# Diff attention: SP queue order per turn, and the step and PSUM columns of the head-output transpose

A Trainium2 kernel in raw Bass, reviewed for correctness before it was run.

## The reference

~~~python
import numpy as np
import jax
import jax.numpy as jnp
def _softmax(x, axis=-1):
    return jax.nn.softmax(x, axis=axis)
def _gelu(x):
    return jax.nn.gelu(x, approximate=True)
def _silu(x):
    return jax.nn.silu(x)
def _sigmoid(x):
    return jax.nn.sigmoid(x)
def _layernorm(x, axis=-1, eps=1e-05):
    m = jnp.mean(x, axis=axis, keepdims=True)
    v = jnp.var(x, axis=axis, keepdims=True)
    return (x - m) / jnp.sqrt(v + eps)
def _scatter_add(tgt, idx, src, axis=0):
    return tgt.at[idx].add(src)
def _segment_sum(src, seg, n):
    return jax.ops.segment_sum(src, seg, n)
kernel_name = 'mk_macaron_d2_jaxref_r8_fcd4b0'
def setup_inputs(seed: int=0):
    np.random.seed(seed)
    _w = jnp.asarray
    def _L0_attn_setup():
        import jax, jax.numpy as jnp
        import numpy as np
        import math
        D_MODEL = 128
        N_HEADS = 16
        HEAD_DIM = D_MODEL // N_HEADS
        LAMBDA_INIT = 0.8 - 0.6 * math.exp(-0.3 * 0)
        EPS = 1e-06
        def _rope_cache(seq_len, head_dim, dtype):
            half = head_dim // 2
            inv_freq = 1.0 / 10000.0 ** (jnp.arange(half, dtype=jnp.float32) / max(half, 1))
            ang = jnp.arange(seq_len, dtype=jnp.float32)[:, None] * inv_freq[None, :]
            return (jnp.cos(ang).astype(dtype)[None, None], jnp.sin(ang).astype(dtype)[None, None])
        def _apply_rope(x, cos, sin):
            half = x.shape[-1] // 2
            x1, x2 = (x[..., :half], x[..., half:])
            return jnp.concatenate([x1 * cos - x2 * sin, x1 * sin + x2 * cos], axis=-1)
        key = jax.random.key(seed)
        ks = jax.random.split(key, 16)
        B, S, D = (2, 256, D_MODEL)
        s = 0.02
        return {'x': jax.random.normal(ks[0], (B, S, D), jnp.float32), 'Wq': jax.random.normal(ks[1], (2 * D, D), jnp.float32) * s, 'bq': jnp.zeros((2 * D,), jnp.float32), 'Wk': jax.random.normal(ks[2], (2 * D, D), jnp.float32) * s, 'bk': jnp.zeros((2 * D,), jnp.float32), 'Wv': jax.random.normal(ks[3], (D, D), jnp.float32) * s, 'bv': jnp.zeros((D,), jnp.float32), 'Wo': jax.random.normal(ks[4], (D, D), jnp.float32) * s, 'bo': jnp.zeros((D,), jnp.float32), 'head_norm_w': jnp.ones((N_HEADS, HEAD_DIM), jnp.float32), 'lq1': jax.random.normal(ks[5], (N_HEADS, HEAD_DIM), jnp.float32) * 0.1, 'lk1': jax.random.normal(ks[6], (N_HEADS, HEAD_DIM), jnp.float32) * 0.1, 'lq2': jax.random.normal(ks[7], (N_HEADS, HEAD_DIM), jnp.float32) * 0.1, 'lk2': jax.random.normal(ks[8], (N_HEADS, HEAD_DIM), jnp.float32) * 0.1}
    _L0_attn_in = _L0_attn_setup()
    def _L0_ffn_setup():
        import jax, jax.numpy as jnp
        import numpy as np
        D, H, E, K, S = (128, 256, 8, 2, 1)
        B, L = (4, 256)
        key = jax.random.key(seed)
        ks = jax.random.split(key, 9)
        std = 0.02
        return {'x': jax.random.normal(ks[0], (B, L, D), dtype=jnp.float32), 'router_w': jax.random.normal(ks[1], (E, D), dtype=jnp.float32) * std, 'experts_bias': jnp.zeros((E,), dtype=jnp.float32), 'w1': jax.random.normal(ks[2], (E, D, H), dtype=jnp.float32) * std, 'w3': jax.random.normal(ks[3], (E, D, H), dtype=jnp.float32) * std, 'w2': jax.random.normal(ks[4], (E, H, D), dtype=jnp.float32) * std, 'sw1': jax.random.normal(ks[5], (S, D, H), dtype=jnp.float32) * std, 'sw3': jax.random.normal(ks[6], (S, D, H), dtype=jnp.float32) * std, 'sw2': jax.random.normal(ks[7], (S, H, D), dtype=jnp.float32) * std}
    _L0_ffn_in = _L0_ffn_setup()
    def _L1_attn_setup():
        import jax, jax.numpy as jnp
        import numpy as np
        B, T, D, H = (4, 256, 128, 16)
        E = D // H
        DH = D // 4
        key = jax.random.key(seed)
        ks = jax.random.split(key, 9)
        s = D ** (-0.5)
        return {'x': jax.random.normal(ks[0], (B, T, D), jnp.float32), 'q_w': jax.random.normal(ks[1], (D, D), jnp.float32) * s, 'k_w': jax.random.normal(ks[2], (D, D), jnp.float32) * s, 'v_w': jax.random.normal(ks[3], (D, D), jnp.float32) * s, 'o_w': jax.random.normal(ks[4], (D, D), jnp.float32) * s, 'cs_w1': jax.random.normal(ks[5], (DH, D), jnp.float32) * s, 'cs_b1': jnp.zeros((DH,), jnp.float32), 'cs_w2': jax.random.normal(ks[6], (H, DH), jnp.float32) * DH ** (-0.5), 'cs_b2': jnp.zeros((H,), jnp.float32), 'decay_params': jax.random.normal(ks[7], (H, E), jnp.float32) + 3.0}
    _L1_attn_in = _L1_attn_setup()
    def _L1_ffn_setup():
        import jax, jax.numpy as jnp
        import numpy as np
        B, S, H, F, G = (8, 256, 128, 512, 128)
        EPS = 1e-05
        def _dequant(q, scales, g):
            K, N = q.shape
            w = (q.astype(jnp.float32) - 128.0).reshape(K // g, g, N) * scales[:, None, :]
            return w.reshape(K, N)
        key = jax.random.key(seed)
        ks = jax.random.split(key, 8)
        x = jax.random.normal(ks[0], (B, S, H), dtype=jnp.float32)
        ln_gamma = jnp.ones((H,), jnp.float32)
        ln_beta = jnp.zeros((H,), jnp.float32)
        fc1_q = jax.random.randint(ks[1], (H, F), 0, 32, dtype=jnp.int32)
        fc2_q = jax.random.randint(ks[2], (F, H), 0, 32, dtype=jnp.int32)
        fc1_scales = jax.random.uniform(ks[3], (H // G, F), jnp.float32) * 0.02 + 0.001
        fc2_scales = jax.random.uniform(ks[4], (F // G, H), jnp.float32) * 0.02 + 0.001
        fc1_bias = jax.random.normal(ks[5], (F,), jnp.float32) * 0.02
        fc2_bias = jax.random.normal(ks[6], (H,), jnp.float32) * 0.02
        return {'x': x, 'ln_gamma': ln_gamma, 'ln_beta': ln_beta, 'fc1_q': fc1_q, 'fc1_scales': fc1_scales, 'fc1_bias': fc1_bias, 'fc2_q': fc2_q, 'fc2_scales': fc2_scales, 'fc2_bias': fc2_bias}
    _L1_ffn_in = _L1_ffn_setup()
    _d = {'L0_attn_x': _L0_attn_in['x'], 'L0_attn_Wq': _L0_attn_in['Wq'], 'L0_attn_bq': _L0_attn_in['bq'], 'L0_attn_Wk': _L0_attn_in['Wk'], 'L0_attn_bk': _L0_attn_in['bk'], 'L0_attn_Wv': _L0_attn_in['Wv'], 'L0_attn_bv': _L0_attn_in['bv'], 'L0_attn_Wo': _L0_attn_in['Wo'], 'L0_attn_bo': _L0_attn_in['bo'], 'L0_attn_head_norm_w': _L0_attn_in['head_norm_w'], 'L0_attn_lq1': _L0_attn_in['lq1'], 'L0_attn_lk1': _L0_attn_in['lk1'], 'L0_attn_lq2': _L0_attn_in['lq2'], 'L0_attn_lk2': _L0_attn_in['lk2'], 'L0_ffn_router_w': _L0_ffn_in['router_w'], 'L0_ffn_experts_bias': _L0_ffn_in['experts_bias'], 'L0_ffn_w1': _L0_ffn_in['w1'], 'L0_ffn_w3': _L0_ffn_in['w3'], 'L0_ffn_w2': _L0_ffn_in['w2'], 'L0_ffn_sw1': _L0_ffn_in['sw1'], 'L0_ffn_sw3': _L0_ffn_in['sw3'], 'L0_ffn_sw2': _L0_ffn_in['sw2'], 'L1_attn_q_w': _L1_attn_in['q_w'], 'L1_attn_k_w': _L1_attn_in['k_w'], 'L1_attn_v_w': _L1_attn_in['v_w'], 'L1_attn_o_w': _L1_attn_in['o_w'], 'L1_attn_cs_w1': _L1_attn_in['cs_w1'], 'L1_attn_cs_b1': _L1_attn_in['cs_b1'], 'L1_attn_cs_w2': _L1_attn_in['cs_w2'], 'L1_attn_cs_b2': _L1_attn_in['cs_b2'], 'L1_attn_decay_params': _L1_attn_in['decay_params'], 'L1_ffn_ln_gamma': _L1_ffn_in['ln_gamma'], 'L1_ffn_ln_beta': _L1_ffn_in['ln_beta'], 'L1_ffn_fc1_q': _L1_ffn_in['fc1_q'], 'L1_ffn_fc1_scales': _L1_ffn_in['fc1_scales'], 'L1_ffn_fc1_bias': _L1_ffn_in['fc1_bias'], 'L1_ffn_fc2_q': _L1_ffn_in['fc2_q'], 'L1_ffn_fc2_scales': _L1_ffn_in['fc2_scales'], 'L1_ffn_fc2_bias': _L1_ffn_in['fc2_bias']}
    _x0 = _d['L0_attn_x']
    _d['L0_attn_x'] = jax.random.normal(jax.random.fold_in(jax.random.key(seed), 1), (16, 256, 128), dtype=_x0.dtype)
    del _x0
    return _d
def reference(L0_attn_x, L0_attn_Wq, L0_attn_bq, L0_attn_Wk, L0_attn_bk, L0_attn_Wv, L0_attn_bv, L0_attn_Wo, L0_attn_bo, L0_attn_head_norm_w, L0_attn_lq1, L0_attn_lk1, L0_attn_lq2, L0_attn_lk2, L0_ffn_router_w, L0_ffn_experts_bias, L0_ffn_w1, L0_ffn_w3, L0_ffn_w2, L0_ffn_sw1, L0_ffn_sw3, L0_ffn_sw2, L1_attn_q_w, L1_attn_k_w, L1_attn_v_w, L1_attn_o_w, L1_attn_cs_w1, L1_attn_cs_b1, L1_attn_cs_w2, L1_attn_cs_b2, L1_attn_decay_params, L1_ffn_ln_gamma, L1_ffn_ln_beta, L1_ffn_fc1_q, L1_ffn_fc1_scales, L1_ffn_fc1_bias, L1_ffn_fc2_q, L1_ffn_fc2_scales, L1_ffn_fc2_bias):
    def _L0_attn_ref(x, Wq, bq, Wk, bk, Wv, bv, Wo, bo, head_norm_w, lq1, lk1, lq2, lk2):
        import jax, jax.numpy as jnp
        import numpy as np
        import math
        D_MODEL = 128
        N_HEADS = 16
        HEAD_DIM = D_MODEL // N_HEADS
        LAMBDA_INIT = 0.8 - 0.6 * math.exp(-0.3 * 0)
        EPS = 1e-06
        def _rope_cache(seq_len, head_dim, dtype):
            half = head_dim // 2
            inv_freq = 1.0 / 10000.0 ** (jnp.arange(half, dtype=jnp.float32) / max(half, 1))
            ang = jnp.arange(seq_len, dtype=jnp.float32)[:, None] * inv_freq[None, :]
            return (jnp.cos(ang).astype(dtype)[None, None], jnp.sin(ang).astype(dtype)[None, None])
        def _apply_rope(x, cos, sin):
            half = x.shape[-1] // 2
            x1, x2 = (x[..., :half], x[..., half:])
            return jnp.concatenate([x1 * cos - x2 * sin, x1 * sin + x2 * cos], axis=-1)
        B, S, D = x.shape
        H, hd = (N_HEADS, HEAD_DIM)
        dtype = x.dtype
        q = (x @ Wq.T + bq).reshape(B, S, H, 2 * hd).transpose(0, 2, 1, 3)
        k = (x @ Wk.T + bk).reshape(B, S, H, 2 * hd).transpose(0, 2, 1, 3)
        v = (x @ Wv.T + bv).reshape(B, S, H, hd).transpose(0, 2, 1, 3)
        q1, q2 = (q[..., :hd], q[..., hd:])
        k1, k2 = (k[..., :hd], k[..., hd:])
        cos, sin = _rope_cache(S, hd, dtype)
        q1, q2 = (_apply_rope(q1, cos, sin), _apply_rope(q2, cos, sin))
        k1, k2 = (_apply_rope(k1, cos, sin), _apply_rope(k2, cos, sin))
        scale = 1.0 / math.sqrt(hd)
        s1 = jnp.einsum('bhqd,bhkd->bhqk', q1, k1) * scale
        s2 = jnp.einsum('bhqd,bhkd->bhqk', q2, k2) * scale
        causal = jnp.triu(jnp.ones((S, S), bool), k=1)
        neg = jnp.finfo(dtype).min
        s1 = jnp.where(causal, neg, s1)
        s2 = jnp.where(causal, neg, s2)
        a1 = jax.nn.softmax(s1, axis=-1)
        a2 = jax.nn.softmax(s2, axis=-1)
        lam = LAMBDA_INIT + jnp.exp(jnp.sum(lq1 * lk1, -1)) - jnp.exp(jnp.sum(lq2 * lk2, -1))
        attn = a1 - lam.astype(dtype)[None, :, None, None] * a2
        out = jnp.einsum('bhqk,bhkd->bhqd', attn, v)
        rms = jnp.mean(out * out, axis=-1, keepdims=True)
        out = out * jax.lax.rsqrt(rms + EPS)
        out = out * head_norm_w[None, :, None, :]
        out = out * (1.0 - LAMBDA_INIT)
        out = out.transpose(0, 2, 1, 3).reshape(B, S, D)
        return out @ Wo.T + bo
    def _L0_ffn_ref(x, router_w, experts_bias, w1, w3, w2, sw1, sw3, sw2):
        import jax, jax.numpy as jnp
        import numpy as np
        D, H, E, K, S = (128, 256, 8, 2, 1)
        B, L = (4, 256)
        b, l, d = x.shape
        xf = x.reshape(-1, d)
        sg = jnp.einsum('td,sdh->tsh', xf, sw1)
        su = jnp.einsum('td,sdh->tsh', xf, sw3)
        shared_out = jnp.einsum('tsh,shd->td', jax.nn.silu(sg) * su, sw2)
        logits = xf @ router_w.T + experts_bias
        rw, sel = jax.lax.top_k(logits, K)
        rw = jax.nn.softmax(rw.astype(jnp.float32), axis=-1).astype(x.dtype)
        cw = (jax.nn.one_hot(sel, E, dtype=x.dtype) * rw[..., None]).sum(axis=1)
        g = jnp.einsum('td,edh->teh', xf, w1)
        u = jnp.einsum('td,edh->teh', xf, w3)
        eo = jax.nn.silu(g) * u
        moe_out = jnp.einsum('te,teh,ehd->td', cw, eo, w2)
        return (moe_out + shared_out).reshape(b, l, d)
    def _L1_attn_ref(x, q_w, k_w, v_w, o_w, cs_w1, cs_b1, cs_w2, cs_b2, decay_params):
        import jax, jax.numpy as jnp
        import numpy as np
        B, T, D, H = (4, 256, 128, 16)
        E = D // H
        DH = D // 4
        Bx, Tx, Dx = x.shape
        q = (x @ q_w.T).reshape(Bx, Tx, H, E)
        k = (x @ k_w.T).reshape(Bx, Tx, H, E)
        v = (x @ v_w.T).reshape(Bx, Tx, H, E)
        lc = jax.nn.sigmoid(jnp.tanh(x @ cs_w1.T + cs_b1) @ cs_w2.T + cs_b2)
        base = jax.nn.sigmoid(decay_params)[None, None]
        lam = jnp.clip(base * (1.0 + 0.2 * lc[..., None]), 0.0, 0.9995)
        def step(state, inp):
            qt, kt, vt, dt = inp
            state = state * dt[..., None] + kt[..., None] * vt[:, :, None, :]
            out_t = jnp.einsum('bhe,bhef->bhf', qt, state)
            return (state, out_t)
        init = jnp.zeros((Bx, H, E, E), x.dtype)
        xs = (jnp.swapaxes(q, 0, 1), jnp.swapaxes(k, 0, 1), jnp.swapaxes(v, 0, 1), jnp.swapaxes(lam, 0, 1))
        _, ys = jax.lax.scan(step, init, xs)
        y = jnp.swapaxes(ys, 0, 1).reshape(Bx, Tx, Dx)
        return y @ o_w.T
    def _L1_ffn_ref(x, ln_gamma, ln_beta, fc1_q, fc1_scales, fc1_bias, fc2_q, fc2_scales, fc2_bias):
        import jax, jax.numpy as jnp
        import numpy as np
        B, S, H, F, G = (8, 256, 128, 512, 128)
        EPS = 1e-05
        def _dequant(q, scales, g):
            K, N = q.shape
            w = (q.astype(jnp.float32) - 128.0).reshape(K // g, g, N) * scales[:, None, :]
            return w.reshape(K, N)
        residual = x
        mu = jnp.mean(x, axis=-1, keepdims=True)
        var = jnp.mean(jnp.square(x - mu), axis=-1, keepdims=True)
        h = (x - mu) * jax.lax.rsqrt(var + EPS) * ln_gamma + ln_beta
        hf = h.reshape(-1, H)
        w1 = _dequant(fc1_q, fc1_scales, G)
        y = hf @ w1 + fc1_bias
        y = jax.nn.silu(y)
        w2 = _dequant(fc2_q, fc2_scales, G)
        z = y @ w2 + fc2_bias
        return residual + 0.5 * z.reshape(residual.shape)
    x = L0_attn_x
    x = x + 0.5 * _L0_ffn_ref(_layernorm(x, axis=-1), L0_ffn_router_w, L0_ffn_experts_bias, L0_ffn_w1, L0_ffn_w3, L0_ffn_w2, L0_ffn_sw1, L0_ffn_sw3, L0_ffn_sw2)
    x = x + _L0_attn_ref(_layernorm(x, axis=-1), L0_attn_Wq, L0_attn_bq, L0_attn_Wk, L0_attn_bk, L0_attn_Wv, L0_attn_bv, L0_attn_Wo, L0_attn_bo, L0_attn_head_norm_w, L0_attn_lq1, L0_attn_lk1, L0_attn_lq2, L0_attn_lk2)
    x = x + 0.5 * _L0_ffn_ref(_layernorm(x, axis=-1), L0_ffn_router_w, L0_ffn_experts_bias, L0_ffn_w1, L0_ffn_w3, L0_ffn_w2, L0_ffn_sw1, L0_ffn_sw3, L0_ffn_sw2)
    x = x + 0.5 * _L1_ffn_ref(_layernorm(x, axis=-1), L1_ffn_ln_gamma, L1_ffn_ln_beta, L1_ffn_fc1_q, L1_ffn_fc1_scales, L1_ffn_fc1_bias, L1_ffn_fc2_q, L1_ffn_fc2_scales, L1_ffn_fc2_bias)
    x = x + _L1_attn_ref(_layernorm(x, axis=-1), L1_attn_q_w, L1_attn_k_w, L1_attn_v_w, L1_attn_o_w, L1_attn_cs_w1, L1_attn_cs_b1, L1_attn_cs_w2, L1_attn_cs_b2, L1_attn_decay_params)
    x = x + 0.5 * _L1_ffn_ref(_layernorm(x, axis=-1), L1_ffn_ln_gamma, L1_ffn_ln_beta, L1_ffn_fc1_q, L1_ffn_fc1_scales, L1_ffn_fc1_bias, L1_ffn_fc2_q, L1_ffn_fc2_scales, L1_ffn_fc2_bias)
    return x
_drawn_inputs = setup_inputs
def setup_inputs(seed=0):
    import zlib
    import numpy as np
    out = dict(_drawn_inputs(seed))
    spreads = {'L0_attn_bq': (0.0, 0.8),
     'L0_attn_bk': (0.0, 0.8),
     'L0_attn_bv': (0.0, 0.1),
     'L0_attn_bo': (0.0, 0.1),
     'L0_attn_head_norm_w': (1.0, 0.2),
     'L0_ffn_experts_bias': (0.0, 0.8),
     'L1_attn_cs_b1': (0.0, 2.0),
     'L1_attn_cs_b2': (0.0, 0.78),
     'L1_ffn_ln_gamma': (1.0, 0.2),
     'L1_ffn_ln_beta': (0.0, 0.1)}
    factors = {'L0_attn_Wq': 8.0,
     'L0_attn_Wk': 8.0,
     'L0_attn_lq1': 8.0,
     'L0_attn_lk1': 8.0,
     'L0_attn_lq2': 8.0,
     'L0_attn_lk2': 8.0,
     'L0_ffn_router_w': 8.0,
     'L0_ffn_w1': 7.148,
     'L0_ffn_w3': 7.001,
     'L0_ffn_w2': 7.821,
     'L0_ffn_sw1': 4.877,
     'L0_ffn_sw3': 4.727,
     'L0_ffn_sw2': 5.048,
     'L1_attn_cs_w1': 3.302,
     'L1_ffn_fc1_bias': 64.0,
     'L1_ffn_fc2_bias': 64.0}
    for name, (base, spread) in spreads.items():
        noise = np.random.default_rng([zlib.crc32(name.encode()), seed]).standard_normal(out[name].shape)
        drawn = base * np.exp(spread * noise) if base else spread * noise
        out[name] = jnp.asarray(drawn.astype(out[name].dtype))
    for name, factor in factors.items():
        out[name] = (out[name] * factor).astype(out[name].dtype)
    return out
~~~

## The kernel before

This version passed the check below.

Parts that the change does not touch are left out, as marked.

~~~python
from contextlib import ExitStack
import numpy as np
import concourse.bass as bass
from concourse import mybir
F32 = mybir.dt.float32
F32R = mybir.dt.float32r
F16 = mybir.dt.float16
BF16 = mybir.dt.bfloat16
I32 = mybir.dt.int32
ALU = mybir.AluOpType
ACT = mybir.ActivationFunctionType
AX = mybir.AxisListType
P = 128
TG = 4
GN = TG * P
LN_EPS = 1e-5
REGION = 4096 + 256
PAD = 16
SLOT = 256
SLOTS = 39
ROW = 2 * P + 4
NO_TOKEN = 1 << 20
LAMBDA_INIT = 0.8 - 0.6
LEAD = (10, 3, 9)
ADDED = 1
FETCH_RING = 4
# ... lines 27 to 34 left out
class Names:
# ... lines 36 to 42 left out
    def sem(self, name):
        sem = self.nc.alloc_semaphore(f"{self.prefix}_{name}")
        self.sems.append(sem)
        return sem
    def sb(self, name, shape, dt):
        return self.ctx.enter_context(self.nc.sbuf_tensor(f"{self.prefix}_{name}", shape, dt))
    def ps(self, name, shape, dt):
        return self.ctx.enter_context(self.nc.psum_tensor(f"{self.prefix}_{name}", shape, dt))
# ... lines 51 to 70 left out
class ExpertWeights:
    def __init__(self, nc, ctx, w, tiles):
        self.w = w
        D, E = w["router_T"].shape
        NE, H = E + 1, w["w1"].shape[2]
        NC = H // P
# ... lines 77 to 104 left out
        self.xs = nc.dram_tensor("exp_xs", [rows, ROW], F16, kind="Internal").ap()
        self.ys = nc.dram_tensor("exp_ys", [pairs + SLOTS * SLOT, P], F32, kind="Internal").ap()
        self.results = self.ys[0:pairs].rearrange("(n p i) d -> p n i d", p=P, i=2)
    CONSTS = 9 * 16
# ... lines 109 to 118 left out
def sorted_moe(nc, tag, x, ident, neghalf, made, ew, first_layer, fetched_here, x_in=None, later=None, deq=None, ahead=0, fetch=None, begin=None):
    w = ew.w
    E = ew.router_hi.shape[1]
    NE = E + 1
    H = ew.up_hi.shape[3]
    NC = H // P
    NT = x.shape[1] - TG
    NG = NT // TG
    TB = 2 * TG
    BATCHES = [(ahead, NG)] if ahead else [(0, 1), (1, 2)] + [(g, g + 2) for g in range(2, NG, 2)]
    assert ahead in (0, NG - 1)
    NB = len(BATCHES)
    J = SLOT // P
    XR, HR, YR = 8, 4, 4
    YG = 2 if first_layer else 4
    AHEAD = 4
    LAST = -3.0e38
# ... lines 136 to 143 left out
    NI = len(items)
# ... lines 145 to 164 left out
    with ExitStack() as ctx:
# ... lines 166 to 290 left out
        def _(sp):
# ... lines 292 to 320 left out
            if fetched_here:
                for t in range(TG):
                    sp.dma_start(yg[:, 0, t], ew.results[:, t]).then_inc(tile_in[t], 16)
            if fetch:
                for g in range(1, FETCH_RING):
                    sp.dma_start(yg[:, g], ew.results[:, g * TG:(g + 1) * TG]).then_inc(fetch.come[g], 16)
            for k in range(1, fetched_here):
                if k >= YG:
                    sp.wait_ge(fetch_used, k - YG + 1)
                sp.dma_start(yg[:, k % YG], ew.results[:, k * TG:(k + 1) * TG]).then_inc(fetched[k % YG], 16)
        @block.gpsimd
        def _(pool):
# ... lines 333 to 379 left out
        def _(a):
            def split_high(e):
                a.wait_ge(up_in[e], 32)
                nc.scalar.activation(ew.up_hi[:, e], up[:, e], ACT.Copy).then_inc(up_hi_done, 1)
            def normalise(g):
                a.wait_ge(shift_ready, g - ahead + 1)
# ... lines 386 to 391 left out
            def high(g):
                a.wait_ge(xn_ready, g - ahead + 1)
                nc.scalar.activation(xh_of(g)[:, :, 0:P], xn[:, g % 2], ACT.Copy).then_inc(xn_hi, 1)
            def keep_xT(g):
                a.wait_ge(xT_in_psum, g - ahead + 1)
                nc.scalar.activation(xT[:, g].rearrange("p a n -> p (a n)"), t_ps[:, g % 2], ACT.Copy).then_inc(xT_ready, 1)
            def gate_tanh():
                a.wait_ge(gap_ready, NB)
                nc.scalar.activation(tgap[:], gap[:], ACT.Tanh, scale=0.5).then_inc(tgap_ready, 1)
            def shared_act(g):
# ... lines 402 to 407 left out
            def shared_high(g):
                for c in range(NC):
                    n = g * NC + c
                    a.wait_ge(s_h, n + 1)
                    if n >= HR:
                        a.wait_ge(s_done, (n - HR) // NC + 1)
                    nc.scalar.activation(h_hi[:, n % HR], h[:, c], ACT.Copy).then_inc(s_hi, 1)
            def item_act(i):
                a.wait_ge(g_ready, i + 1)
# ... lines 417 to 419 left out
            def item_high(i):
                a.wait_ge(h_ready, i + 1)
                if i >= HR:
                    a.wait_ge(y_in_psum, i - HR + 1)
                nc.scalar.activation(h_hi[:, i % HR], h[:, i % 2], ACT.Copy).then_inc(hi_ready, 1)
            def keep_y(s):
                i = at["slot", s]
                a.wait_ge(y_in_psum, i + 1)
                if s >= YR:
                    a.wait_ge(y_stored[s % YR], 16 * J * (s // YR))
                nc.scalar.activation(y_sb[:, s % YR].rearrange("p j d -> p (j d)"), o_ps[:, i % 2, 0:J * P], ACT.Copy).then_inc(y_ready, 1)
            order = [E] + list(range(E)) if first_layer else []
            if begin:
# ... lines 433 to 471 left out
        def _(dve):
# ... lines 473 to 732 left out
            if fetched_here:
                for t in range(TG + 1):
                    if t < TG:
                        dve.wait_ge(tile_in[t], 16)
                        nc.vector.scalar_tensor_tensor(x[:, t], yg[:, 0, t, 0], gate[:, 0, t:t + 1], x[:, t], ALU.mult, ALU.add).then_inc(x_added, 1)
                    if t:
                        dve.wait_ge(x_added, 2 * t - 1 if t < 2 else 2 * t - 2)
                        n = t - 1
                        nc.vector.scalar_tensor_tensor(x[:, n], yg[:, 0, n, 1], gate[:, 1, n:n + 1], x[:, n], ALU.mult, ALU.add).then_inc(x_added, 1)
                n_added = 2 * TG
                dve.wait_ge(x_added, n_added)
                nc.vector.engine_nop().then_inc(fetch_used, 1)
            for k in range(1, fetched_here):
                dve.wait_ge(fetched[k % YG], 16 * (k // YG + (k % YG > 0)))
                for i in range(2):
                    if i:
# ... lines 749 to 960 left out
class DiffWeights:
    def __init__(self, nc, ctx, w):
        self.w = w
        nm = Names(nc, ctx, "later")
        D, QKV = w["wqkv"].shape
        HD = w["rope_cos"].shape[2]
# ... lines 967 to 987 left out
    DIFF_LOADS = 9 * 16
class LastWeights:
    def __init__(self, nc, ctx, w):
        self.w = w
        F = w["fc1_q"].shape[1]
# ... lines 993 to 1023 left out
    FFN_LOADS, LIN_LOADS = 6 * 16, 7 * 16
class Dequantized:
    def __init__(self, nc, ctx, later):
        F = later.q1.shape[1]
# ... lines 1028 to 1051 left out
def quantized_ffn(nc, tag, x, ident, neghalf, made, w, out_tiles=None, stored=None, ew=None, fetch=None, following=None):
    NC = w.NC
    NG = x.shape[1] // TG - 1
    with ExitStack() as ctx:
# ... lines 1056 to 1091 left out
        def _(sp):
            if ew:
                for g in range(FETCH_RING, NG):
                    if g - FETCH_RING >= ADDED:
                        sp.wait_ge(second_added, TG * (g - FETCH_RING - ADDED + 1))
                    sp.dma_start(fetch.yg[:, g % FETCH_RING], ew.results[:, g * TG:(g + 1) * TG]).then_inc(fetch.come[g % FETCH_RING], 16)
            if out_tiles is None:
                return
# ... lines 1100 to 1139 left out
        def _(a):
            def high(g):
                a.wait_ge(hT_in_psum, g + 1)
                if g >= 2:
                    a.wait_ge(y_in_psum, (g - 1) * NC)
                nc.scalar.activation(hT_hi[:, g % 2], t_ps[:], ACT.Copy).then_inc(hT_hi_ready, 1)
            def silu(g, c):
                a.wait_ge(y_in_psum, g * NC + c + 1)
# ... lines 1148 to 1316 left out
def diff_attention(nc, tag, x, ident, neghalf, made, later, ew, routed):
    HEADS, HD = 16, 8
    MAPS = 2 * HEADS
    CH = MAPS // 4
    S = 2 * P
    NB = (x.shape[1] - TG) // 2
    STEPS = 24
    HALF = 12
    EXPS = 20
    EXP_HALF = EXPS // 2
    LAG = 4
    RING = 6
    PAIRS = EXPS // 2
    QB = 32
    KB = 64
    SCORE_UNITS = ((0, 0, 4), (1, 0, 4), (2, 0, 4), (3, 0, 4)) + tuple((i, c, 2) for i in (4, 5, 6, 7) for c in (0, 2))
    WIDE = [((2 * k, 0, 0), (2 * k + 1, 0, 256)) for k in range(4)]
    MIXED = [((2 * k, 1, 0), (2 * k + 1, 1, 192), (k, 2, 384)) for k in range(4)]
    NARROW = [tuple((4 + h, 2, P * h) for h in range(4)), tuple((h, 3, KB * h) for h in range(8))]
    EXP_UNITS = WIDE + MIXED + NARROW
    QKV = 3 * MAPS * HD - MAPS * HD // 2
    QK = MAPS * HD
    PARTS = ((0, QK), (QK, QKV))
    LO = 32
    SCALE = HD ** -0.5
    PACK = 32
    USED = 3 * HD + 1
    RMS_EPS = 1e-6
    FILL = {1: 5, 3: 5, 8: 8, 12: 8, 14: 9, 17: 4}
    WEIGH_AT = 1
    NORMALISE_AT = {8: (0,), 9: (1,), 10: (2, 3)}
    ADD_AT = (4, 7)
    SEND_AT = {4: (16, 18, 20, 22), 8: (10, 13, 16, 18, 19, 20, 22, 23)}
    with ExitStack() as ctx:
# ... lines 1351 to 1399 left out
        on = osq
        onT = nm.sb("onT", [P, S], F32)
        s_ps = nm.ps("s_ps", [P, 2, 512], F32)
        st_ps = nm.ps("st_ps", [P, 2, 512], F32)
        ot_ps = nm.ps("ot_ps", [P, 2, 512], F32)
        m_ps = nm.ps("m_ps", [P, 2, 512], F32)
        m16 = [m_ps[:, i].bitcast(F16) for i in range(2)]
        if ew:
            yg = nm.sb("yg", [P, 2, 2, P], F32)
        if routed:
            E = ew.region.shape[1]
# ... lines 1411 to 1426 left out
            n_words = ew.xh[:, :, :, 2 * P:].bitcast(F32)
            r_ps = m_ps[:, 1, 0:TG * E].rearrange("p (t e) -> p t e", e=E)
            c_ps = m_ps[:, 1, 0:(TG + 1) * E].rearrange("p (t e) -> p t e", e=E)
        fetched = nm.sem("fetched")
        fetch_weighed = nm.sem("fetch_weighed")
        fetch_added = nm.sem("fetch_added")
        v_zeroed = nm.sem("v_zeroed")
        v_dup_in = nm.sem("v_dup_in")
# ... lines 1435 to 1451 left out
        rope_taken = nm.sem("rope_taken")
        v_taken = nm.sem("v_taken")
        rot_ready = nm.sem("rot_ready")
        pack_hi = nm.sem("pack_hi")
# ... lines 1456 to 1471 left out
        o_in_psum = nm.sem("o_in_psum")
        o_weighted = nm.sem("o_weighted")
        ms_ready = nm.sem("ms_ready")
        rms_ready = nm.sem("rms_ready")
# ... lines 1476 to 1479 left out
        onT_in_psum = nm.sem("onT_in_psum")
        onT_ready = nm.sem("onT_ready")
        n_own = nm.sem("n_own")
        n_var_ready = nm.sem("n_var_ready")
# ... lines 1484 to 1500 left out
        def turns(engine, turn):
            for it in range(NB + 3):
                turn(*[b if 0 <= b < NB else None for b in (it, it - 1, it - 2, it - 3)], it % 2)
        def groups(D):
            if not routed or D is None or D < 2:
# ... lines 1506 to 1523 left out
        def _(sp):
# ... lines 1525 to 1527 left out
            def spread_values(b):
                sp.wait_ge(v_taken, b + 1)
                if b >= 1:
                    sp.wait_ge(v_ready, b)
                for i in range(2):
                    for j in range(2):
                        sp.dma_start(v_new[KB * j:KB * j + KB, i::2], v_raw[KB * i:KB * i + KB]).then_inc(v_dup_in, 16)
            def block_queries(b, half):
                sp.wait_ge(packT_ready, b * 4 + (4 if half else 1))
                if b >= 1:
                    sp.wait_ge(s_ready, (b - 1) * STEPS + HALF * (half + 1))
                for r in range(4):
                    rows = slice(PACK * r, PACK * r + PACK)
                    sp.dma_start(q_block[rows, chunks(half), :, r], qT[rows, b % 3, chunks(half)].rearrange(
                        "p c (i q) -> p c i q", q=QB)).then_inc(q_block_in[half], 16)
            def pair_keys(b, half):
                sp.wait_ge(packT_ready, b * 4 + 3)
                if b >= 1:
                    sp.wait_ge(st_ready, (b - 1) * EXPS + EXP_HALF * (half + 1))
                for r in range(4):
                    rows = slice(PACK * r, PACK * r + PACK)
                    sp.dma_start(k_pair[rows, r // 2, chunks(half), :, r % 2], kT[rows, b % 2, chunks(half)].rearrange(
                        "p c (i k) -> p c i k", k=KB)).then_inc(k_pair_in[half], 16)
            def peaks(b, half):
                sp.wait_ge(peakT_ready, b * 2 + half + 1)
                for r in range(4):
                    row = PACK * r + USED - 1
                    sp.dma_start(qT[row:row + 1, b % 3, chunks(half)].rearrange("p c (i q) -> p (c i) q", q=QB),
                                 peakT[half][:, QB * r:QB * r + QB].unsqueeze(1)).then_inc(peaks_in[half], 16)
            def turn(A, B, C, D, par):
                if B is not None:
                    block_queries(B, 1)
                if C is not None:
                    pair_keys(C, 1)
                    peaks(C, 1)
                if B is not None:
                    pair_keys(B, 0)
                    peaks(B, 0)
                if A is not None:
                    spread_values(A)
                    block_queries(A, 0)
                    if ew and A + 2 < NB:
                        if A >= 1:
                            sp.wait_ge(fetch_added, A * 2)
                        sp.dma_start(yg[:], ew.results[:, 2 * A + 4:2 * A + 6]).then_inc(fetched, 16)
            turns(sp, turn)
            for half in range(2):
                sp.wait_ge(q_block_in[half], NB * 64)
                sp.wait_ge(k_pair_in[half], NB * 64)
                sp.wait_ge(peaks_in[half], NB * 64)
            sp.wait_ge(v_dup_in, NB * 64)
            if routed:
                for i in range(2):
                    sp.wait_ge(scattered[i], len(range(i, routed - 1, 2)) * 2 * TG * 16)
        @block.gpsimd
        def _(pool):
            def scale_of(b):
                pool.wait_ge(var_ready, b + 1)
                nc.gpsimd.tensor_tensor(rstd[:], var[:], neghalf[:, 0:2], ALU.pow).then_inc(rstd_ready, 1)
            p_step = Steps(pool, p_own, 3)
            def rms_of(b):
                pool.wait_ge(guess_ready, b + 1)
                p_step.begin(b)
                p_step(nc.gpsimd.tensor_tensor(polish[:], guess[:], guess[:], ALU.mult))
                p_step(nc.gpsimd.tensor_tensor(polish[:], polish[:], ms[:], ALU.mult))
                p_step(nc.gpsimd.tensor_scalar(polish[:], polish[:], -0.5, 1.5, ALU.mult, ALU.add))
                p_step.end()
                nc.gpsimd.tensor_tensor(rms[:], guess[:], polish[:], ALU.mult).then_inc(rms_ready, 1)
            def weigh_fetched(A):
                pool.wait_ge(fetched, A * 16)
                gates = ew.gate[:, :, A * 2 + 2:A * 2 + 4].rearrange("p i t -> p t i")
                nc.gpsimd.tensor_tensor(yg[:], yg[:], gates.unsqueeze(3).broadcast_to([P, 2, 2, P]), ALU.mult).then_inc(fetch_weighed, 1)
            def add_fetched(A, i):
                if i == 0:
                    pool.wait_ge(fetch_weighed, A)
                else:
                    pool.wait_ge(fetch_added, A * 2 - 1)
                tiles = x[:, A * 2 + 2:A * 2 + 4]
                nc.gpsimd.tensor_tensor(tiles, tiles, yg[:, :, i], ALU.add).then_inc(fetch_added, 1)
            def keep_v(b, par):
                for share, to in ((upper, v[:, par, :, :, 0:HD]), (branch, v[:, par, :, :, 2 * HD:3 * HD])):
# ... lines 1609 to 1621 left out
            def turn(A, B, C, D, par):
                norms, routes, places, sends = groups(D)
                for u in range(STEPS):
# ... lines 1625 to 1654 left out
                    if D is not None and u == 8:
                        rms_of(D)
                    if ew and A is not None and 1 <= A < NB - 1:
                        if u == WEIGH_AT:
                            weigh_fetched(A)
# ... lines 1660 to 1663 left out
        def _(a):
            def zeros(n):
                return neghalf[:, 0:1].broadcast_to([P, n])
            nc.scalar.preload_act_table_set("natural_log_exp_and_others")
            nc.scalar.activation(v[:].rearrange("p a b c d -> p (a b c d)"), zeros(2 * (S // KB) * HEADS * PACK), ACT.Copy, scale=0.0).then_inc(v_zeroed, 1)
            def normalise(g, tiles):
                if tiles[0] == 0:
# ... lines 1671 to 1681 left out
            def keep_peaks(b, i):
                a.wait_ge(peakT_in_psum, b * 2 + i + 1)
                if not below(b, 1):
                    a.wait_ge(peaks_in[i], b * 64)
                nc.scalar.activation(peakT[i], m16[1][0:MAPS, 0:P], ACT.Copy).then_inc(peakT_ready, 1)
            def turn(A, B, C, D, par):
                norms, routes, places, sends = groups(D)
                for u in range(STEPS):
# ... lines 1690 to 1696 left out
                    if C is not None:
                        if u == 1:
                            keep_peaks(C, 1)
                        if u == 14:
                            a.wait_ge(pv_done, C * PAIRS + PAIRS // 2)
                            if not below(C, 1):
                                a.wait_ge(o_in_psum, C)
                            nc.scalar.activation(oT[:, 0], ot_ps[:, 0], ACT.Copy).then_inc(oT_copied[0], 1)
                    if norms is not None:
                        if u in NORMALISE_AT:
                            normalise(norms, NORMALISE_AT[u])
                        if u == 18:
                            a.wait_ge(n_xn_ready, len(NORMALISE_AT) * (norms + 1))
                            if norms >= 2:
                                a.wait_ge(scattered[norms % 2], norms // 2 * 2 * TG * 16)
                            nc.scalar.activation(ew.xh[:, norms % 2, :, 0:P], n_xn[:], ACT.Copy).then_inc(n_hi, 1)
                    g = routes if u == 3 and places is None else norms if u == 21 and norms == routed - 1 else None
                    if g is not None:
                        a.wait_ge(n_xT_in_psum, g + 1)
                        nc.scalar.activation(ew.xT[:, g].rearrange("p a n -> p (a n)"), m16[1], ACT.Copy).then_inc(n_xT_ready, 1)
                    if A is not None:
                        if u == 13:
                            a.wait_ge(v_in_psum, A + 1)
                            if B is not None:
                                a.wait_ge(v_dup_in, (B + 1) * 64)
                            nc.scalar.activation(v_raw[:].rearrange("p j h d -> p (j h d)"), m_ps[:, 0, 0:S], ACT.Copy).then_inc(v_taken, 1)
                    if D is not None:
                        if u == 8:
                            guess_rms(D)
                        if u == 14:
                            a.wait_ge(onT_in_psum, D + 1)
                            nc.scalar.activation(onT[:], m_ps[:, 0, 0:S], ACT.Copy).then_inc(onT_ready, 1)
                    if B is not None and u == 15:
                        keep_peaks(B, 0)
                    if A is not None:
                        if u == 2:
                            a.wait_ge(xT_in_psum, A + 1)
                            nc.scalar.activation(xT_hi[:], m_ps[:, 0, 0:S], ACT.Copy, bias=1.0).then_inc(xT_hi_ready, 1)
                        if u == 4 and below(A, 1):
                            nc.scalar.activation(q_block[:].rearrange("p c i r q -> p (c i r q)").bitcast(F32), zeros(2 * CH * S),
                                                 ACT.Copy, scale=0.0).then_inc(packs_ready, 1)
                            nc.scalar.activation(k_pair[:].rearrange("p t c i r k -> p (t c i r k)").bitcast(F32), zeros(2 * CH * S),
                                                 ACT.Copy, scale=0.0).then_inc(packs_ready, 1)
                        if u == 5 and below(A, 1):
                            a.wait_ge(lam_summed, 1)
                            nc.scalar.activation(lam_exp[:], lam_sum[:], ACT.Exp).then_inc(lam_exped, 1)
                        if u in (11, 12):
                            j = u - 11
                            a.wait_ge(rot_ready, A * 2 + j + 1)
                            if j == 0:
                                if below(A, 1):
                                    a.wait_ge(packs_ready, 7)
                                else:
                                    a.wait_ge(packT_in_psum, A * 4)
                            src = rot[:, j, 0:MAPS].unsqueeze(2).broadcast_to([P, MAPS, 2, HD])
                            dst = q_pack[:, j].rearrange("p m (r d) -> p m r d", d=2 * HD)[:, :, :, 0:HD]
                            nc.scalar.activation(dst, src, ACT.Copy).then_inc(pack_hi, 1)
                        if u in (17, 18):
                            j = u - 17
                            src = rot[:, j, MAPS:].unsqueeze(2).broadcast_to([P, MAPS, 2, HD])
                            dst = k_pack[:, j, :, 0:2 * HD].rearrange("p m (r d) -> p m r d", d=HD)
                            nc.scalar.activation(dst, src, ACT.Copy).then_inc(pack_hi, 1)
                        if u in (16, 23):
                            half = int(u == 23)
                            a.wait_ge(packT_in_psum, A * 4 + (4 if half else 1))
                            nc.scalar.activation(qT[:, A % 3, 4 * half:4 * half + 4], m16[0].rearrange("p (c q) -> p c q", q=S),
                                                 ACT.Copy).then_inc(packT_ready, 1)
                        if u in (21, 22):
                            j = u - 21
# ... lines 1766 to 1770 left out
                            nc.scalar.activation(kT[:, A % 2, :, j * P:(j + 1) * P], m16[1 - j].rearrange("p (c q) -> p c q", q=P),
                                                 ACT.Copy).then_inc(packT_ready, 1)
            turns(a, turn)
        @block.vector
        def _(dve):
# ... lines 1776 to 1806 left out
            def prepare_packs():
# ... lines 1808 to 1813 left out
                nc.vector.tensor_reduce(lam_sum[:], lam_in[:, 0:2], op=ALU.add, axis=AX.X).then_inc(lam_summed, 1)
                nc.vector.tensor_copy(ident_h[:], ident[:]).then_inc(prepared, 1)
            def prepare_branch():
                nc.vector.tensor_copy(ident_bf[:], ident[:])
                nc.vector.tensor_copy(mask[:], later.causal[:, 0:QB].unsqueeze(1).broadcast_to([P, 4, QB]))
                nc.vector.tensor_copy(mask_T[:], later.causal[:, QB:].unsqueeze(1).broadcast_to([P, 8, KB]))
# ... lines 1820 to 1840 left out
            def weigh(b):
                d_step.begin(b)
                dve.wait_ge(o_in_psum, b + 1)
                columns = m_ps[:].rearrange("p j (m w) -> p j m w", w=2 * HD)
                d_step(nc.vector.reciprocal(inv[:], columns[:, :, :, HD]))
                nc.vector.tensor_tensor(weighted[:].rearrange("p j h r d -> p (j h r) d"), columns[:, :, :, 0:HD].rearrange("p j m d -> p (j m) d"),
                                        inv[:].rearrange("p j m -> p (j m)").unsqueeze(2).broadcast_to([P, 2 * MAPS, HD]),
                                        ALU.mult).then_inc(o_weighted, 1)
            def combine(b):
                dve.wait_ge(o_weighted, b + 1)
                d_step(nc.vector.tensor_tensor(o[:], weighted[:, :, :, 0], weighted[:, :, :, 1], ALU.add))
                d_step(nc.vector.tensor_tensor(osq[:], o[:], o[:], ALU.mult))
# ... lines 1853 to 1855 left out
            def rotate(A, j):
# ... lines 1857 to 1861 left out
                dve.wait_ge(qk_in_psum, A + 1)
                qk = m_ps[:, :, j * QK:(j + 1) * QK].rearrange("p b (m d) -> p b m d", d=HD)
                cos = by_cos[:, j].rearrange("p (b m) d -> p b m d", b=2)
                sin = by_sin[:].rearrange("p (b m) d -> p b m d", b=2)
# ... lines 1866 to 1983 left out
            def turn(A, B, C, D, par):
                norms, routes, places, sends = groups(D)
                for u in range(STEPS):
# ... lines 1987 to 2007 left out
                    if ew and A is not None:
                        if u == 20 and 1 <= A < NB - 1:
                            dve.wait_ge(fetch_added, A * 2)
                    if A is not None:
                        if u == 20:
# ... lines 2013 to 2041 left out
            turns(dve, turn)
            dve.wait_ge(x_added, NB)
        @block.tensor
        def _(pe):
# ... lines 2046 to 2101 left out
            def bank_free(A, D):
                if A is not None:
                    pe.wait_ge(rope_taken, A * 2 + 2)
                else:
                    pe.wait_ge(o_weighted, D + 1)
            def transpose_x(g):
                pe.wait_ge(n_lo, g + 1)
# ... lines 2109 to 2138 left out
            def turn(A, B, C, D, par):
                norms, routes, places, sends = groups(D)
                for u in range(STEPS):
# ... lines 2142 to 2160 left out
                    if u == 1 and A is not None:
# ... lines 2162 to 2164 left out
                        for j in range(2):
                            last = nc.tensor.transpose(m_ps[:, 0, j * P:(j + 1) * P], xn[:, j], ident[:])
                        last.then_inc(xT_in_psum, 1)
                    if u == 2 and routes is not None and places is None:
# ... lines 2169 to 2179 left out
                    if u == 5 and D is not None:
# ... lines 2181 to 2192 left out
                        elif places is not None:
                            pe.wait_ge(ranks_taken, places + 1)
                        for j in range(2):
                            for c in range(4):
                                at = (c % 2) * S + j * P
                                last = nc.tensor.transpose(m_ps[:, j, c * P:(c + 1) * P], oT[:, c // 2, at:at + P], ident[:])
                        last.then_inc(o_in_psum, 1)
                    if u == 7 and A is not None:
                        pe.wait_ge(xT_ready, A + 1)
                        if below(A, 1):
                            pe.wait_ge(prepared, 1)
                        if C is not None:
                            pe.wait_ge(peakT_ready, C * 2 + 2)
                        if D is not None:
                            pe.wait_ge(o_weighted, D + 1)
                        for j in range(2):
                            for part in range(2):
                                last = project(m_ps[:, part, j * QK:(j + 1) * QK], j, slice(part * QK, (part + 1) * QK))
                        last.then_inc(qk_in_psum, 1)
                    if u == 12 and A is not None:
                        pe.wait_ge(rope_taken, A * 2 + 2)
                        for j in range(2):
                            last = project(m_ps[:, 0, j * P:(j + 1) * P], j, slice(2 * QK, QKV))
                        last.then_inc(v_in_psum, 1)
                    if routes is not None and u == 13:
                        bank_free(A, D)
                        if places is None:
                            router_product(routes)
                        else:
                            ranks(routes)
                    if u == 14 and D is not None:
                        pe.wait_ge(on_ready, D + 1)
                        if A is not None:
                            pe.wait_ge(v_taken, A + 1)
                        else:
                            pe.wait_ge(o_weighted, D + 1)
                        for j in range(2):
                            last = nc.tensor.transpose(m_ps[:, 0, j * P:(j + 1) * P], on[:, j].rearrange("p h d -> p (h d)"), ident[:])
                        last.then_inc(onT_in_psum, 1)
                    if u == 15 and B is not None:
                        if routes is not None:
                            pe.wait_ge(logits_taken, routes + 1)
                        if A is not None:
                            pe.wait_ge(rope_taken, A * 2 + 2)
                        elif D is not None:
                            pe.wait_ge(o_weighted, D + 1)
                        peaks_T(B, 0)
                    if A is not None and u in (15, 23):
                        half = int(u == 23)
                        if half == 0:
                            pe.wait_ge(pack_lo_q, A * 2 + 2)
                            pe.wait_ge(v_taken, A + 1)
                            if below(A, 1):
                                pe.wait_ge(prepared, 2)
                            if D is not None:
                                pe.wait_ge(onT_ready, D + 1)
                        else:
                            pe.wait_ge(packT_ready, A * 4 + 3)
                        for c in range(4):
                            for j in range(2):
                                last = nc.tensor.transpose(m16[0][:, c * S + j * P:c * S + (j + 1) * P],
                                                           q_pack[:, j, 4 * (4 * half + c):4 * (4 * half + c) + 4].rearrange("p m e -> p (m e)"),
                                                           ident_h[:])
                        last.then_inc(packT_in_psum, 1)
                    if u == 16 and D is not None:
                        pe.wait_ge(onT_ready, D + 1)
                        if routes is not None:
                            pe.wait_ge(logits_taken, routes + 1)
# ... lines 2261 to 2266 left out
                        for j in range(2):
                            out = m_ps[:, 1, j * P:(j + 1) * P]
                            nc.tensor.matmul(out, two_ones[:], wo_rows[:], start=True, stop=False)
                            last = nc.tensor.matmul(out, onT[:, j * P:(j + 1) * P], wo[:], start=False, stop=True)
                        last.then_inc(y_in_psum, 1)
                    if A is not None and u in (20, 21):
# ... lines 2273 to 2291 left out
def linear_attention(nc, tag, x, ident, neghalf, made, later, norm):
    NF = later.lin_wo.shape[1]
    CS = later.lin_c.shape[1]
    NG = x.shape[1] // TG - 1
    S = 2 * P
    RING = 4
    STATES = 4
    LAG = 3
    HALF_F = NF // 2
    DECAY_MAX = 0.9995
    with ExitStack() as ctx:
# ... lines 2303 to 2388 left out
        def _(a):
# ... lines 2390 to 2399 left out
            def high(g, b):
                a.wait_ge(xT_in_psum, g + 1)
                nc.scalar.activation(xT_hi[:, b], tkq_ps[:], ACT.Copy).then_inc(xT_hi_ready, 1)
            def hidden(g):
                a.wait_ge(hid_in_psum, g + 1)
# ... lines 2405 to 2414 left out
            def copy_kq(g, b, which):
                a.wait_ge(kq_in_psum, g * 2 + which + 1)
                nc.scalar.activation((kT, qT)[which][:, b], tkq_ps[:], ACT.Copy).then_inc(kq_ready, 1)
            def copy_v(g, f):
                a.wait_ge(v_ready, g * NF + f + 1)
                if not early(g, 1) or f >= 4:
                    a.wait_ge(kv_pool, g * HALF_F + f // 2 - 1)
                nc.scalar.activation(v_sb[:, (f // 2) % 2], v_ps[:, 1], ACT.Copy).then_inc(v_copied, 1)
            normalise(0, 0)
            a.wait_ge(prepared, 1)
# ... lines 2425 to 2599 left out
class Begin:
    def __init__(self, x, x_tiles, x_in, ident, ident_in, neghalf, made, experts):
        self.x, self.x_tiles, self.x_in = x, x_tiles, x_in
        self.ident, self.ident_in, self.neghalf, self.made = ident, ident_in, neghalf, made
        self.experts = experts
    def load(self, sp):
        n = self.x_tiles.shape[1] // len(self.x_in)
        for q, arrived in enumerate(self.x_in):
            tiles = slice(q * n, (q + 1) * n)
            sp.dma_start(self.x[:, tiles], self.x_tiles[:, tiles]).then_inc(arrived, 16)
            if q == 0:
                sp.dma_start(self.ident[:], self.ident_in).then_inc(self.experts.consts_in, 16)
                self.experts.load_consts(sp)
    def clear(self, dve):
        T = self.x_tiles.shape[1]
        dve.memset(self.neghalf[:], -0.5)
        dve.memset(self.x[:, T:], 0.0).then_inc(self.made, 1)
def build(nc, phases, x_d, const, ins, out_d):
    T = x_d.shape[0] * x_d.shape[1] // P
    NG = T // TG
# ... lines 2620 to 2675 left out
_NAMES = ['L0_attn_x', 'L0_attn_Wq', 'L0_attn_bq', 'L0_attn_Wk', 'L0_attn_bk', 'L0_attn_Wv', 'L0_attn_bv', 'L0_attn_Wo', 'L0_attn_bo', 'L0_attn_head_norm_w', 'L0_attn_lq1', 'L0_attn_lk1', 'L0_attn_lq2', 'L0_attn_lk2', 'L0_ffn_router_w', 'L0_ffn_experts_bias', 'L0_ffn_w1', 'L0_ffn_w3', 'L0_ffn_w2', 'L0_ffn_sw1', 'L0_ffn_sw3', 'L0_ffn_sw2', 'L1_attn_q_w', 'L1_attn_k_w', 'L1_attn_v_w', 'L1_attn_o_w', 'L1_attn_cs_w1', 'L1_attn_cs_b1', 'L1_attn_cs_w2', 'L1_attn_cs_b2', 'L1_attn_decay_params', 'L1_ffn_ln_gamma', 'L1_ffn_ln_beta', 'L1_ffn_fc1_q', 'L1_ffn_fc1_scales', 'L1_ffn_fc1_bias', 'L1_ffn_fc2_q', 'L1_ffn_fc2_scales', 'L1_ffn_fc2_bias']
def layout(inputs):
# ... lines 2678 to 2684 left out
    E = d["router_T"].shape[1]
# ... lines 2686 to 2688 left out
    T = d["x"].shape[0] * d["x"].shape[1]
# ... lines 2690 to 2706 left out
    d["causal"] = np.concatenate([np.tile(np.triu(late[0:32, 0:32], 1), (4, 1)), np.tile(np.tril(late[0:64, 0:64], -1), (2, 1))], axis=1)
# ... lines 2708 to 2723 left out
def program(nc, arrays, phases="abcdef"):
    ins = {k: nc.dram_tensor(f"in_{k}", v.shape, mybir.dt.from_np(v.dtype), kind="ExternalInput").ap()
           for k, v in arrays.items()}
    out = nc.dram_tensor("out_0", arrays["x"].shape, F32, kind="ExternalOutput").ap()
# ... lines 2728 to 2737 left out
~~~

## The change

The change shortens waits inside a turn of `diff_attention`. On the SP queue it issues the routed-result fetch into `yg` ahead of `peaks(B, 0)`, and it sends the query blocks before the value spread. On the tensor engine it moves the transpose of the normalised head outputs one step earlier. That transpose now uses columns S to 2S of `m_ps` bank 0, so it no longer shares addresses with the value projection and need not wait for the projection to be copied out.

~~~diff
--- before.py
+++ after.py
@@ -1561,16 +1561,17 @@
                     pair_keys(C, 1)
                     peaks(C, 1)
                 if B is not None:
                     pair_keys(B, 0)
+                if A is not None and ew and A + 2 < NB:
+                    if A >= 1:
+                        sp.wait_ge(fetch_added, A * 2)
+                    sp.dma_start(yg[:], ew.results[:, 2 * A + 4:2 * A + 6]).then_inc(fetched, 16)
+                if B is not None:
                     peaks(B, 0)
                 if A is not None:
+                    block_queries(A, 0)
                     spread_values(A)
-                    block_queries(A, 0)
-                    if ew and A + 2 < NB:
-                        if A >= 1:
-                            sp.wait_ge(fetch_added, A * 2)
-                        sp.dma_start(yg[:], ew.results[:, 2 * A + 4:2 * A + 6]).then_inc(fetched, 16)
             turns(sp, turn)
             for half in range(2):
                 sp.wait_ge(q_block_in[half], NB * 64)
                 sp.wait_ge(k_pair_in[half], NB * 64)
@@ -1724,9 +1725,9 @@
                         if u == 8:
                             guess_rms(D)
                         if u == 14:
                             a.wait_ge(onT_in_psum, D + 1)
-                            nc.scalar.activation(onT[:], m_ps[:, 0, 0:S], ACT.Copy).then_inc(onT_ready, 1)
+                            nc.scalar.activation(onT[:], m_ps[:, 0, S:2 * S], ACT.Copy).then_inc(onT_ready, 1)
                     if B is not None and u == 15:
                         keep_peaks(B, 0)
                     if A is not None:
                         if u == 2:
@@ -2219,16 +2220,12 @@
                         if places is None:
                             router_product(routes)
                         else:
                             ranks(routes)
-                    if u == 14 and D is not None:
+                    if u == 13 and D is not None:
                         pe.wait_ge(on_ready, D + 1)
-                        if A is not None:
-                            pe.wait_ge(v_taken, A + 1)
-                        else:
-                            pe.wait_ge(o_weighted, D + 1)
                         for j in range(2):
-                            last = nc.tensor.transpose(m_ps[:, 0, j * P:(j + 1) * P], on[:, j].rearrange("p h d -> p (h d)"), ident[:])
+                            last = nc.tensor.transpose(m_ps[:, 0, S + j * P:S + (j + 1) * P], on[:, j].rearrange("p h d -> p (h d)"), ident[:])
                         last.then_inc(onT_in_psum, 1)
                     if u == 15 and B is not None:
                         if routes is not None:
                             pe.wait_ge(logits_taken, routes + 1)
~~~

## The check

The check is the build for the chip, then a run in the instruction-level simulator with its race detector on. The run must end, and the outputs must be finite and agree with the reference within bounds. The ways it can end:

A. it passes
B. a data race: two accesses to the same memory (SBUF, PSUM or DRAM) that nothing orders, a PSUM bank conflict among them
C. a semaphore race: a wait that different increments can meet, or an increment or clear that is not ordered with a wait and can change what the wait sees
D. deadlock or hang: instructions wait on each other for ever, whether the build finds the cycle, the simulator stops, or the run times out
E. NaN or inf turns up in an output or on the way
F. wrong values: finite, but they differ from the reference by more than the check allows
G. a read of memory that was never written or still holds another tile's data, or an access out of bounds
H. the build refuses the kernel: no space, an operand or instruction that the hardware rules do not allow, or a check of the builder such as low-precision accumulation
I. the chip stops the program with an error

## The review, before the run

**PSUM bank 0 at steps 12 to 14 (least trusted).** `m_ps` is `[P, 2, 512]` F32, so `m_ps[:, 0]` is exactly one 2 KiB bank.
- At u == 12 PE projects the values into `m_ps[:, 0, j * P:(j + 1) * P]`, columns 0–255, and raises `v_in_psum`.
- At u == 13 ACT waits `v_in_psum, A + 1`, reads `m_ps[:, 0, 0:S]` into `v_raw` and raises `v_taken`.
- The old transpose at u == 14 waited `v_taken, A + 1` before writing bank 0.
- The new one at u == 13 writes `m_ps[:, 0, S + j * P:S + (j + 1) * P]`, columns 256–511, after `pe.wait_ge(on_ready, D + 1)` only.

The byte ranges are disjoint, but the bank and all four partition quadrants are shared. The Trainium skill's "PSUM — Partial Sum Buffer" says a TensorE write and a ScalarE read in one bank and quadrant collide even on disjoint columns, and that software must order them.

**Is there an indirect order?** `on` comes from `weighted`, `o`, `ms`, ACT's `guess_rms(D)` at u == 8 and Pool's `rms_of(D)` at u == 8. All of these concern block D, and the only one on ACT, `guess_rms(D)`, precedes ACT's value copy in program order. The shown consumers of `v_taken` and `v_raw` are SP's `spread_values` and, before the change, this PE wait. PE's remaining waits on `v_taken` come at u == 15.

PE work at step 13 can depend on earlier exponentials, but the ACT copy sits after ACT's step-13 leading work and itself waits for PE's step 12. Nothing visible puts the copy before the transposes. With 32 tiles, NB is 16, so A and D are both live for turns 3 to 15, thirteen times. When B is live the copy also waits `v_dup_in, (B + 1) * 64`, which can delay it further into PE's transposes.

The surrounding code keeps whole-bank order. The value projection waits `rope_taken, A * 2 + 2`, although its columns overlap only the first rotation's read. `bank_free` waits the same way.

**Other bank 0 hazards, safe.**
- The rotation's read of columns 256–511 is closed by `rope_taken` at u == 12.
- With A absent, `o_weighted` is implied by `on_ready`, since `on` derives from `weighted`.
- The q-pack transposes at u == 15 rewrite the whole bank but wait `v_taken` and `onT_ready`.
- ACT's read moved to `S:2 * S` and still waits `onT_in_psum, D + 1`, so shape and layout match.
- A transpose's start may clear written bits in the bank, but the value accumulation is finished and its data stays.

**yg.** The fetch in turn A ≥ 1 waits `fetch_added, A * 2`, reached by Pool's second add in that turn (`ADD_AT = (4, 7)`). That add follows `fetched, A * 16`. So one fetch is in flight at a time, the semaphore is unambiguous, and the buffer is free. The fetch at A = 0 is now issued first in its turn on SP. Its results were produced by the earlier phase, which already fetched from the same DRAM tensor.

**SP order and deadlock.** `peaks(B, 0)` needs ACT's step 15, so waiting first for Pool's step 7 adds no visible cycle. `block_queries(A, 0)` needs `packT_ready, A * 4 + 1` from ACT's step 16 and `s_ready` from step 11 of B. `spread_values(A)` comes after it, and ACT's own wait for that comes at step 13 of the next turn. Totals of `q_block_in`, `v_dup_in` and `fetched` are unchanged, so the final waits still match. A residual risk is `on` being produced in a hidden DVE line later than PE's step 13. The old use at u == 14 makes that unlikely.

**Numerics, dtypes, bounds.** The transposes are the same F32 operations into 256 valid columns. `onT` is still fully written before use. No new operand form appears, so a build refusal is unlikely.

The main suspicion is not closed by any line: PE writes bank 0 while ACT may still be reading it.

Chances: A 17%, B 72%, C 2%, D 4%, E 1%, F 1%, G 1%, H 1%, I 1%.

Forecast: B.

## The result

The version failed with a data race.

~~~text
PsumBankConflict: PSUM bank conflict (core 0): Activation READ(diff_m_ps) and the earlier PE WRITE(diff_m_ps) both use PSUM bank 6, partitions 0-31, and nothing orders them: the earlier instruction is PE instruction #2302 and engine Activation is only synchronized with PE instructions through #2295. Two engines may not access one 2048-byte PSUM bank within the same 32-partition quadrant at the same time, reads included and whether or not their bytes overlap (here partitions 0-127 on PE and 0-127 on Activation): the bank is one single-ported RAM per partition and the hardware does not arbitrate. On trn2 the NEFF runs to completion and NRT reports TRAINIUM_NC_ERROR_TYPE_PSUM_COLLISION (NRT_EXEC_COMPLETED_WITH_ERR, code 1004), a colliding read can return corrupted data and a colliding Activation or DVE write is mostly dropped; measured for every pairing of a PE write, an Activation read or write and a DVE read or write in one block, clean across quadrants and across banks. Order the two with a semaphore wait, or put them on different banks. (neuron-cc's scheduler fences such pairs, in a pass concourse does not run; Tile serializes the accesses to each PSUM bank.)
Prior Instruction I-12820 :  PE Matmult out=[dt.float32@diff_m_ps_set+384:[[1024, 128], [1, 128]]] in=[dt.float32@all_ident_set:[[128, 128], [1, 128]], dt.float32@diff_osq_set+128:[[256, 128], [1, 128]]] start_tensor_calc=True stop_tensor_calc=True is_transpose=True tile_size=(128, 128) tile_position=(0, 0)  update:S[diff_onT_in_psum]++1
Current Instruction I-8500 : ACT Activation wait:S[diff_v_dup_in]>=192 out=[dt.float32@diff_v_raw_set:[[256, 128], [1, 256]]] in=[dt.float32@diff_m_ps_set:[[1024, 128], [1, 256]], 0, 1, 0] func=ActivationFunctionType.Copy  update:S[diff_v_taken]++1
~~~

## The repair

A later version passed the same check. Against the failing version:

~~~diff
--- before.py
+++ after.py
@@ -1712,18 +1712,20 @@
                                 a.wait_ge(scattered[norms % 2], norms // 2 * 2 * TG * 16)
                             nc.scalar.activation(ew.xh[:, norms % 2, :, 0:P], n_xn[:], ACT.Copy).then_inc(n_hi, 1)
                     g = routes if u == 3 and places is None else norms if u == 21 and norms == routed - 1 else None
                     if g is not None:
                         a.wait_ge(n_xT_in_psum, g + 1)
                         nc.scalar.activation(ew.xT[:, g].rearrange("p a n -> p (a n)"), m16[1], ACT.Copy).then_inc(n_xT_ready, 1)
                     if A is not None:
                         if u == 13:
                             a.wait_ge(v_in_psum, A + 1)
+                            if D is not None:
+                                a.wait_ge(onT_in_psum, D + 1)
                             if B is not None:
                                 a.wait_ge(v_dup_in, (B + 1) * 64)
                             nc.scalar.activation(v_raw[:].rearrange("p j h d -> p (j h d)"), m_ps[:, 0, 0:S], ACT.Copy).then_inc(v_taken, 1)
                     if D is not None:
                         if u == 8:
                             guess_rms(D)
                         if u == 14:
                             a.wait_ge(onT_in_psum, D + 1)
                             nc.scalar.activation(onT[:], m_ps[:, 0, S:2 * S], ACT.Copy).then_inc(onT_ready, 1)
~~~

## Why

The fault lies between two accesses to bank 0 of `m_ps`. The tool names it PSUM bank 6 and gives partitions 0-127 on both engines.

The first access is the transpose that the change moved to `if u == 13 and D is not None:`. It writes `m_ps[:, 0, S + j * P:S + (j + 1) * P]`. The tool's prior instruction writes at `diff_m_ps_set+384`. With S = 256 and P = 128, that is the j = 1 transpose, and it carries the `onT_in_psum` increment.

The second access is ACT's copy of the value projection at its own u == 13, which reads `m_ps[:, 0, 0:S]` into `v_raw`. The tool shows it with `wait:S[diff_v_dup_in]>=192`. The code waits `(B + 1) * 64`, so B = 2, and `turns` then gives A = 3, C = 1 and D = 0. This is turn 3, the first in which A and D are both live.

In the passing version PE waited `pe.wait_ge(v_taken, A + 1)` before the transposes, so the copy came first and the transposes second. The change removed that wait. What remained was:
- PE waits `on_ready, D + 1`, which does not depend on this copy in any line shown.
- ACT waits `v_in_psum, A + 1`, raised by the projection at u == 12, before the transposes.
- ACT waits `onT_in_psum, D + 1` only at u == 14, after the copy.

So no shown wait orders these two accesses either way. In the simulated order the transpose came first, as PE #2302, while ACT was synchronised with PE only through #2295. The column shift separates the bytes (columns 0–255 read, 256–511 written), but both ranges lie in one 2048-byte bank, and the check works by bank and quadrant.

The repair adds `a.wait_ge(onT_in_psum, D + 1)` under `if D is not None:` before the copy. The last transpose raises that semaphore on completion, once per D, so the copy starts only after the transposes have finished. The order is now the reverse of the original: transposes, then value copy, then the `onT` copy. PE's next shown write to the bank, the q-pack transposes at u == 15, still waits `v_taken` and, when D is live, `onT_ready`.

This is a real cure: it orders the two accesses with a completion semaphore. It closes no cycle, because PE's transposes no longer wait for `v_taken`, and the repaired version passed. The wait at u == 14 stays, and is already met whenever A is live.

The SP queue order, the earlier `yg` fetch, the new columns and the dropped `o_weighted` wait all remain in the passing version, so none of them fails this check by itself. The columns are still needed, because the transposes now come before the value projection has been copied out.

The evidence does not settle whether the later SP issue of `spread_values` changed the simulated timing. It also shows no time gained or lost.

## On a chip

Yes, if the two accesses overlap in time: the Trainium skill's "PSUM — Partial Sum Buffer" reports that a TensorE write and a ScalarE read in one bank and quadrant raise `PSUM_COLLISION` even on disjoint columns, and that colliding reads mostly get wrong data, which here would be the values in `v_raw`. The tool message also says that the bytes need not overlap and that a colliding read can return corrupted data, and it gives code 1004. No chip run of this kernel is shown, so how often the two would overlap is open.

## The review in hindsight

The forecast was right. The deciding step was "The byte ranges are disjoint, but the bank and all four partition quadrants are shared", followed by the search for an indirect order through `on`, `v_taken` and `v_raw`, which found none. It also named turn 3 as the first turn in which A and D are both live, which is the turn the run reports.

One small gap: the review closed with "PE writes bank 0 while ACT may still be reading it" and stated its conclusion for one direction, that nothing visible puts the copy before the transposes. The run reported the other direction, with the transpose earlier and the copy unsynchronised with it. The line that shows this side open is ACT's wait on `onT_in_psum` at u == 14, one step after the value copy. Asking the question both ways could also have pointed to the repair, which orders the transposes first.

## What to carry to other kernels

When a change moves PSUM output to unused columns in order to drop a wait, check whether the new columns share a 2 KiB bank and a 32-partition quadrant with another engine's access. Disjoint bytes are not enough. If they share both, look for a semaphore chain in either direction. If a wait on the other engine is to replace the dropped one, check that it waits for completion, that the reversed order overwrites nothing still unread, that every other access the old wait ordered is still ordered, and that no cycle closes. Count the turns in which both accesses are live, since pipeline stages that meet only after a few turns hide the pair in the first ones.
